# A change to a kernel

A Trainium2 kernel in Tile for eight cores. Each change is traced through the code before it is run; then its result is given, and at the end why.

## The inputs

From the reference program:

~~~python
kernel_name = 'mk_recurrent_d1_jaxref_r8_742706'
~~~

The reference program's inputs, by name, type and shape, before any split over the cores:

~~~text
L0_attn_hidden_states: bfloat16 [4, 512, 256]
L0_attn_in_proj_w: bfloat16 [1344, 256]
L0_attn_conv_w: bfloat16 [768, 4]
L0_attn_conv_b: bfloat16 [768]
L0_attn_dt_bias: bfloat16 [64]
L0_attn_A_log: bfloat16 [64]
L0_attn_D: bfloat16 [64]
L0_attn_norm_w: bfloat16 [512]
L0_attn_out_proj_w: bfloat16 [256, 512]
L0_ffn_w_gate_up: bfloat16 [2048, 256]
L0_ffn_w_proj: bfloat16 [256, 1024]
~~~

## The kernel

This version passes the check below.

~~~python
import numpy as np
import ml_dtypes
import concourse.bass as bass
from concourse import mybir
from concourse.libnrt import CoreAddress
from concourse.replica_groups import get_dma_mask_from_physical, logical_to_physical_core_id
BF = mybir.dt.bfloat16
F32 = mybir.dt.float32
ACT = mybir.ActivationFunctionType
OP = mybir.AluOpType
AX = mybir.AxisListType
G8 = [list(range(8))]
A8 = ("core_a", "core_b", "hbm")
def input_shard_spec():
    return {
        "L0_attn_hidden_states": (("core_a", "core_b"), None, None),
        "L0_ffn_w_gate_up": (A8, None),
        "L0_ffn_w_proj": (None, A8),
    }
LV = (64, 32, 16, 8, 4, 2)
def _route(arm, rank):
    base = arm.logical - arm.logical % 8
    src = logical_to_physical_core_id(arm.logical, arm.pa.node_id)
    dst = logical_to_physical_core_id(base + rank, arm.pa.node_id)
    a = CoreAddress.from_physical(dst)
    return {"pid": a.pnc, "routing_id": a.rid, "dma_engine_mask": get_dma_mask_from_physical(src, dst)}
def _decay_masks():
    k = np.arange(128)[:, None]
    s = np.arange(128)[None, :]
    c = [k > s]
    for m in LV[1:]:
        c.append((k > s) & (s % (2 * m) < m) & (k < 2 * m * (s // (2 * m)) + m))
    c.append((k == s + 1) & (s % 2 == 0))
    r = []
    for m in LV:
        t = np.arange(128)
        t = t[t % (2 * m) >= m][None, :]
        r.append((k >= 2 * m * (t // (2 * m)) + m) & (k <= t))
    r.append(k <= s)
    return np.concatenate(c + r, 1).astype(ml_dtypes.bfloat16)
def _pair_masks():
    s = np.arange(128)[:, None]
    t = np.arange(128)[None, :]
    c = [(s == t)]
    for m in LV[1:] + (1,):
        c.append((s // (2 * m) == t // (2 * m)) & (s % (2 * m) < m) & (t % (2 * m) >= m))
    return np.concatenate(c, 1).astype(ml_dtypes.bfloat16)
def kernel(tc, ins, outs):
    nc = tc.nc
    x_d = ins["L0_attn_hidden_states"]
    win_d = ins["L0_attn_in_proj_w"]
    cw_d = ins["L0_attn_conv_w"]
    cb_d = ins["L0_attn_conv_b"]
    out = outs[0]
    dm_d = nc.inline_tensor(_decay_masks(), name="dm_tab")
    pm_np = _pair_masks()
    pm_d = nc.inline_tensor(np.ascontiguousarray(pm_np[:, 128:]), name="pm_tab")
    id_np = np.concatenate([pm_np[:, :128], np.zeros((128, 1)), np.ones((128, 1))], 1).astype(ml_dtypes.bfloat16)
    id_d = nc.inline_tensor(id_np, name="id_tab")
    with tc.sbuf_pool(name="sb", bufs=1) as sb, tc.psum_pool(name="ps", bufs=4) as pp:
        def T(shape, dt, name):
            return sb.tile(shape, dt, name=name)
        def PS(shape=(128, 512), dt=F32, tag="pt"):
            return pp.tile(list(shape), dt, name=tag, tag=tag)
        wall = T([128, 8, 512], BF, "wall")
        wpj = T([128, 8, 256], BF, "wpj")
        Sx = T([128, 512], BF, "Sx")
        oall = [T([128, 8, 256], BF, f"oall{b}") for b in range(2)]
        with tc.manual_schedule():
            def load_w(eng, dst, g, q):
                eng.dma_start(
                    out=dst[64 * q:64 * q + 64, :, :],
                    in_=win_d[512 * g:512 * g + 512, :].rearrange("(h k q) d -> q h k d", k=4, q=2)[q],
                )
            xt = T([128, 4, 256], BF, "xt")
            nc.sync.dma_start(out=xt[:], in_=x_d[0].rearrange("(b p) d -> p b d", p=128))
            nc.scalar.preload_act_table_set("natural_log_exp_and_others")
            cwx = T([128, 4, 4], BF, "cwx")
            cwB = T([128, 2, 4], BF, "cwB")
            idt = T([128, 130], BF, "idt")
            nc.scalar.dma_start(out=idt[:], in_=id_d[:, :])
            winB = T([64, 5, 256], BF, "winB")
            winX = T([128, 4, 256], BF, "winX")
            winG = T([128, 4, 256], BF, "winG")
            nc.sync.dma_start(out=winB[:], in_=win_d[1024:1344, :].rearrange("(k p) d -> p k d", p=64))
            load_w(nc.sync, winX, 1, 0)
            load_w(nc.gpsimd, winX, 1, 1)
            for q in range(2):
                nc.gpsimd.dma_start(out=cwx[64 * q:64 * q + 64], in_=cw_d[0:512, :].rearrange("(h k q) i -> q h k i", k=4, q=2)[q])
            nc.gpsimd.dma_start(out=cwB[:], in_=cw_d[512:768, :].rearrange("(k p) i -> p k i", p=128))
            cbr = T([1, 768], BF, "cbr")
            nc.scalar.dma_start(out=cbr[:], in_=cb_d[:].unsqueeze(0))
            alog = T([128, 64], BF, "alog")
            nc.scalar.dma_start(out=alog[:], in_=ins["L0_attn_A_log"][:].unsqueeze(0).broadcast_to([128, 64]))
            dtb = T([1, 64], BF, "dtb")
            nc.scalar.dma_start(out=dtb[:], in_=ins["L0_attn_dt_bias"][:].unsqueeze(0))
            fw = T([128, 12, 64], BF, "fw")
            nc.sync.dma_start(out=fw[:, 0:8, :], in_=ins["L0_ffn_w_gate_up"].rearrange("(r p) (g e) -> p r g e", p=128, e=64))
            nc.sync.dma_start(out=fw[:, 8:12, :], in_=ins["L0_ffn_w_proj"].rearrange("(r p) (g e) -> p r g e", p=128, e=64))
            dm = T([128, 1408], BF, "dm")
            nc.sync.dma_start(out=dm[:], in_=dm_d[:, :])
            wout = T([128, 2, 512], BF, "wout")
            nc.sync.dma_start(out=wout[:], in_=ins["L0_attn_out_proj_w"].rearrange("(r p) c -> p r c", p=128))
            load_w(nc.sync, winG, 0, 0)
            load_w(nc.sync, winG, 0, 1)
            pm = T([128, 768], BF, "pm")
            nc.sync.dma_start(out=pm[:], in_=pm_d[:, :])
            cbB = T([128, 2], BF, "cbB")
            dsk = T([128, 64], BF, "dsk")
            nc.sync.dma_start(out=cbB[:], in_=cb_d[512:768].rearrange("(k p) -> p k", p=128))
            nc.sync.dma_start(out=dsk[:], in_=ins["L0_attn_D"][:].unsqueeze(0).broadcast_to([128, 64]))
            nw = T([128, 4], BF, "nw")
            for q in range(2):
                nc.sync.dma_start(out=nw[64 * q:64 * q + 64, :], in_=ins["L0_attn_norm_w"].rearrange("(h k q) -> q h k", k=4, q=2)[q])
            with tc.collective(replica_groups=G8, shared_outs=[wall[:], wpj[:], Sx[:], oall[0][:], oall[1][:]], sems=9) as cc:
                _body(nc, tc, sb, T, PS, cc, locals())
def _body(nc, tc, sb, T, PS, cc, L):
    (xt, idt, winB, winX, winG, cwx, cwB, cbB, dtb, alog, cbr, dm, fw, dsk, pm, wout, nw, wall, wpj, Sx, oall, out) = (
        L[n] for n in "xt idt winB winX winG cwx cwB cbB dtb alog cbr dm fw dsk pm wout nw wall wpj Sx oall out".split())
    sem_w, sem_p, sem_s, *sem_o = cc.sems
    V, P, A = nc.vector, nc.gpsimd, nc.scalar
    ident = idt[:, 0:128]
    def bc(ap, n):
        return ap.unsqueeze(1).broadcast_to([128, n, 64])
    def ph(ap):
        return ap.rearrange("s b (p h) -> s b p h", h=64)
    def ph1(ap):
        return ap.rearrange("s (p h) -> s p h", h=64)
    def wb(w2):
        return w2.unsqueeze(2).broadcast_to([128, 2, 8, 64])
    ep = T([128, 4], F32, "ep")
    V.memset(ep[:, 0:1], 1e-5)
    V.memset(ep[:, 1:2], float(np.finfo(np.float32).eps))
    mh = T([128, 2], F32, "mh")
    V.memset(mh[:], -0.5)
    ones = T([128, 256], BF, "ones")
    V.memset(ones[:], 1.0)
    def warm(n, tag="pt"):
        pwm = PS(tag=tag)
        for _ in range(n):
            nc.tensor.matmul(pwm[:, 0:256], lhsT=ones[:, 0:128], rhs=ones[:], start=True, stop=True)
    warm(15)
    pid_v = V.partition_id()
    half_v = pid_v % 2
    own = [nc.s_assert_within(half_v * 2 + b, 0, 3) for b in range(2)]
    def xown(b):
        return xt[:, bass.ds(own[b], 1), :].rearrange("p a d -> p (a d)") if b < 2 else xt[:, 1, :]
    st = T([128, 3, 6], F32, "st")
    mv = [T([128, n, 2], F32, f"mv{n}") for n in (2, 1)]
    rs = [T([128, n], F32, f"rs{n}") for n in (2, 1)]
    def rstd(i):
        rl = T([128, 2 - i], F32, f"rl{i}")
        A.activation(out=rl[:], in_=mv[i][:, :, 1], func=ACT.Ln, bias=ep[:, 0:1])
        A.activation(out=rs[i][:], in_=rl[:], func=ACT.Exp, scale=-0.5)
    for b in range(2):
        V.bn_stats(out=st[:, b, :], in_=xown(b))
    for b in range(2):
        V.bn_aggr(out=mv[0][:, b, :], in_=st[:, b, :])
    rstd(0)
    V.bn_stats(out=st[:, 2, :], in_=xown(2))
    V.bn_aggr(out=mv[1][:, 0, :], in_=st[:, 2, :])
    rstd(1)
    cwf = T([128, 6, 4], F32, "cwf")
    dgB = T([128, 2, 4, 128], BF, "dgB")
    dgX = [T([128, 4, 128], BF, f"dgX{k}") for k in range(4)]
    def diag(eng, k, i):
        o = dgB[:, k - 4, i, :] if k >= 4 else dgX[k][:, i, :]
        eng.tensor_scalar(out=o, in0=ident, scalar1=cwf[:, k, i:i + 1], scalar2=None, op0=OP.mult)
    flag = T([128, 1], F32, "flag")
    V.tensor_copy(flag[:], idt[:, bass.ds(128 + half_v, 1)])
    P.tensor_copy(cwf[:, 0:4], cwx[:])
    cbf = T([128, 2], F32, "cbf")
    xn = T([128, 3, 256], BF, "xn")
    rsh = T([128, 1], F32, "rsh")
    def normalize(b):
        V.tensor_scalar(out=xn[:, b, :], in0=xown(b), scalar1=mv[b // 2][:, b % 2, 0:1], scalar2=rsh[:] if b == 2 else rs[0][:, b:b + 1], op0=OP.subtract, op1=OP.mult)
    for b in range(2):
        normalize(b)
    V.tensor_tensor(out=rsh[:], in0=rs[1][:], in1=flag[:], op=OP.mult)
    V.tensor_copy(cwf[:, 4:6], cwB[:])
    normalize(2)
    for i in range(3):
        diag(V, 5, i)
    for i in range(4):
        diag(P, 3, i)
    for k in (2, 1):
        for i in range(4):
            diag(P, k, i)
    P.tensor_copy(cbf[:], cbB[:])
    diag(P, 0, 3)
    nwf = T([128, 4], F32, "nwf")
    P.tensor_copy(nwf[:], nw[:])
    absum = T([128, 12], F32, "absum")
    scb = T([128, 12], BF, "scb")
    rsc = T([128, 12], F32, "rsc")
    qr = T([128, 12, 64], BF, "qr")
    qw = T([128, 12, 64], BF, "qw")
    winT = T([128, 2, 512], BF, "winT")
    wgT = T([128, 2, 512], BF, "wgT")
    winBT = T([128, 2, 320], BF, "winBT")
    xnT = T([128, 2, 260], BF, "xnT")
    def copy(eng, out, in_):
        if eng is A:
            A.copy(out=out, in_=in_)
        else:
            eng.tensor_copy(out, in_)
    def w_tr(src, m, n, tag="pt", between=()):
        pt = PS((128, 2, 512), BF, tag)
        for k in range(n):
            if k < len(between):
                between[k]()
            for kd in range(2):
                nc.tensor.transpose(pt[:, kd, m * k:m * k + m], src[:, k, kd * 128:kd * 128 + 128], ident[0:m, 0:m])
        return pt
    ptB = w_tr(winB, 64, 5)
    A.copy(out=winBT[:], in_=ptB[:, :, 0:320])
    for i in range(4):
        A.activation(out=dgB[:, 0, i, :], in_=ident, func=ACT.Copy, scale=cwf[:, 4, i:i + 1])
    pt = PS((128, 2, 512), BF)
    def xn_tr(b):
        for kd in range(2):
            nc.tensor.transpose(pt[:, kd, b * 128:b * 128 + 128], xn[:, b, kd * 128:kd * 128 + 128], ident)
    def halo_tr():
        for kd in range(2):
            nc.tensor.transpose(pt[:, kd, 256:288], xn[96:128, 2, kd * 128:kd * 128 + 128], ident[96:128, 96:128])
    ptX = w_tr(winX, 128, 4, between=(lambda: xn_tr(0), lambda: xn_tr(1), halo_tr))
    pz = PS((128, 2, 64), tag="py")
    nc.tensor.matmul(pz[:], lhsT=ones[0:1, 0:128], rhs=dtb[0:1, :].unsqueeze(1).broadcast_to([1, 2, 64]), start=True, stop=False)
    pcx = [PS(tag="py") for b in range(2)]
    def bias(b):
        nc.tensor.matmul(pcx[b][:], lhsT=ones[0:1, 0:128], rhs=cbr[0:1, 0:512].rearrange("o (h p) -> o p h", p=8), start=True, stop=False)
    bias(0)
    V.tensor_copy(xnT[:, :, 4:260], pt[:, :, 0:256])
    V.tensor_copy(xnT[:, :, 1:4], pt[:, :, 285:288])
    V.tensor_copy(winT[:], ptX[:])
    for b in range(2):
        for kd in range(2):
            nc.tensor.matmul(pz[:, b, :], lhsT=xnT[:, kd, 4 + 128 * b:132 + 128 * b], rhs=winBT[:, kd, 256:320], start=False, stop=b == 1 and kd == 1)
    az = T([128, 2, 64], F32, "az")
    A.activation(out=az[:], in_=pz[:], func=ACT.Abs)
    eA = T([128, 64], F32, "eA")
    A.activation(out=eA[:], in_=alog[:], func=ACT.Exp)
    ez = T([128, 2, 64], F32, "ez")
    A.activation(out=ez[:], in_=az[:], func=ACT.Exp, scale=-1.0)
    lz = T([128, 2, 64], F32, "lz")
    A.activation(out=lz[:], in_=ez[:], func=ACT.Ln, bias=1.0)
    xbB = T([128, 2, 260], BF, "xbB")
    xbX = T([128, 4, 260], BF, "xbX")
    pxk = {}
    def proj(k):
        px = pxk[k] = PS()
        for kd in range(2):
            lhsT = winBT[:, kd, 128 * (k - 4):128 * (k - 3)] if k >= 4 else winT[:, kd, 128 * k:128 * k + 128]
            nc.tensor.matmul(px[:, 0:259], lhsT=lhsT, rhs=xnT[:, kd, 1:260], start=kd == 0, stop=kd == 1)
    def proj_out(k, eng):
        copy(eng, xbB[:, k - 4, 1:260] if k >= 4 else xbX[:, k, 1:260], pxk[k][:, 0:259])
    proj(5)
    proj(4)
    for k in range(4):
        if k == 3:
            bias(1)
        proj(k)
    proj_out(5, V)
    proj_out(4, V)
    for k in range(4):
        proj_out(k, A)
    dtf = T([128, 2, 64], F32, "dtf")
    dt = T([128, 2, 64], BF, "dt")
    dA = T([128, 2, 2, 64], BF, "dA")
    V.scalar_tensor_tensor(out=dtf[:], in0=pz[:], scalar=0.0, in1=lz[:], op0=OP.max, op1=OP.add)
    for q in range(2):
        V.scalar_tensor_tensor(out=dA[:, :, q, :], in0=dtf[:], scalar=-1.0, in1=bc(eA[:], 2), op0=OP.mult, op1=OP.mult)
    P.tensor_copy(dt[:], dtf[:])
    dA2 = dA[:, :, 0, :]
    wE = T([128, 2, 2, 64], BF, "wE")
    wL = T([128, 7, 2, 64], BF, "wL")
    sfx = dm[:, 0:128]
    pw = PS((128, 4, 128))
    nc.tensor.matmul(pw[:, 0, 0:64], lhsT=sfx, rhs=dA[:, 0, 0, :], start=True, stop=False)
    nc.tensor.matmul(pw[:, 0, 0:64], lhsT=ones[:, 0:128], rhs=dA[:, 1, 0, :], start=False, stop=True)
    nc.tensor.matmul(pw[:, 0, 64:128], lhsT=sfx, rhs=dA[:, 1, 0, :], start=True, stop=True)
    nc.tensor.matmul(pw[:, 1, 0:64], lhsT=sfx, rhs=dA[:, 0, 0, :], start=True, stop=True)
    nc.tensor.matmul(pw[:, 1, 64:128], lhsT=ones[:, 0:128], rhs=dA[:, 0, 0, :], start=True, stop=True)
    nc.tensor.matmul(pw[:, 2, :], lhsT=dm[0:64, 0:128], rhs=dA[0:64, :, 0, :], start=True, stop=True)
    nc.tensor.matmul(pw[:, 3, :], lhsT=dm[:, 128:256], rhs=dA2, start=True, stop=True)
    pw2 = PS((128, 4, 128))
    for j in range(4):
        nc.tensor.matmul(pw2[:, j, :], lhsT=dm[:, 128 * (j + 2):128 * (j + 3)], rhs=dA2, start=True, stop=True)
    pw3 = PS((128, 4, 128))
    nc.tensor.matmul(pw3[:, 0, :], lhsT=dm[:, 768:896], rhs=dA2, start=True, stop=True)
    pwt = []
    for b in range(2):
        p_ = PS(tag=("pt", "py")[b])
        nc.tensor.matmul(p_[:], lhsT=dA[:, b].rearrange("k q h -> k (q h)"), rhs=dm[:, 896:1408], start=True, stop=True)
        pwt.append(p_)
    A.activation(out=wE[:], in_=pw[:, 0:2, :].rearrange("p i (b h) -> p i b h", b=2), func=ACT.Exp)
    A.activation(out=wL[:, 0:2], in_=pw[:, 2:4, :].rearrange("p i (b h) -> p i b h", b=2), func=ACT.Exp)
    A.activation(out=wL[:, 2:6], in_=pw2[:].rearrange("p i (b h) -> p i b h", b=2), func=ACT.Exp)
    A.activation(out=wL[:, 6], in_=pw3[:, 0, :].rearrange("p (b h) -> p b h", b=2), func=ACT.Exp)
    wT = []
    for b in range(2):
        w_ = T([128, 512], BF, f"wT{b}")
        A.activation(out=w_[:], in_=pwt[b][:], func=ACT.Exp)
        wT.append(w_)
    A.preload_act_table_set("silu_and_others")
    MAGIC = 12582912.0
    V.tensor_reduce(out=absum[:], in_=fw[:], axis=AX.X, op=OP.add, apply_absolute_value=True)
    diag(V, 5, 3)
    V.tensor_scalar(out=scb[:], in0=absum[:], scalar1=1.0 / 64, scalar2=1e-8, op0=OP.mult, op1=OP.max)
    diag(V, 0, 0)
    V.reciprocal(out=rsc[:], in_=scb[:])
    diag(V, 0, 1)
    V.tensor_tensor(out=qr[:], in0=fw[:], in1=rsc[:].unsqueeze(2).broadcast_to([128, 12, 64]), op=OP.mult)
    diag(V, 0, 2)
    V.tensor_scalar(out=qr[:], in0=qr[:], scalar1=-1.0, scalar2=1.0, op0=OP.max, op1=OP.min)
    V.tensor_scalar(out=qr[:], in0=qr[:], scalar1=MAGIC, scalar2=-MAGIC, op0=OP.add, op1=OP.add)
    for gs in (slice(0, 8), slice(8, 12)):
        V.tensor_tensor(out=qw[:, gs], in0=qr[:, gs], in1=scb[:, gs].unsqueeze(2).broadcast_to([128, gs.stop - gs.start, 64]), op=OP.mult)
    BC = T([128, 2, 256], BF, "BC")
    pbc = PS((128, 2, 256), tag="py")
    BT, CT = BC[:, 0, :], BC[:, 1, :]
    for j in (1, 0):
        for i in range(4):
            nc.tensor.matmul(pbc[:, j, :], lhsT=dgB[:, j, i, :], rhs=xbB[:, j, 1 + i:257 + i], start=i == 0, stop=i == 3)
    xs = T([128, 2, 512], BF, "xs")
    ptq = PS((128, 8, 128), BF)
    qs = T([128, 768], BF, "qs")
    qf = qw[:].rearrange("p g e -> p (g e)")
    def tr_q(part):
        for i in (range(4), range(4, 6))[part]:
            kd, r = (i // 2, i % 2) if part == 0 else (0, 0)
            c = r * 256 + kd * 128 if part == 0 else 512 + (i - 4) * 128
            nc.tensor.transpose(ptq[:, i, :], qf[:, c:c + 128], ident)
    for b in range(2):
        for k in (3, 2, 1, 0):
            for i in range(4):
                nc.tensor.matmul(pcx[b][:, 128 * k:128 * k + 128], lhsT=xbX[:, k, 1 + i + 128 * b:129 + i + 128 * b], rhs=dgX[k][:, i, :], start=False, stop=k == 0 and i == 3)
    tr_q(0)
    A.activation(out=xs[:, 0, :], in_=pcx[0][:], func=ACT.Silu)
    A.activation(out=BC[:, 1, :], in_=pbc[:, 1, :], func=ACT.Silu, bias=cbf[:, 1:2])
    A.activation(out=xs[:, 1, :], in_=pcx[1][:], func=ACT.Silu)
    A.activation(out=BC[:, 0, :], in_=pbc[:, 0, :], func=ACT.Silu, bias=cbf[:, 0:1])
    xdt = T([128, 2, 512], BF, "xdt")
    XE = T([128, 2, 512], BF, "XE")
    def state_in(b):
        V.tensor_tensor(out=ph1(XE[:, b, :]), in0=ph1(xdt[:, b, :]), in1=bc(wE[:, 0, b, :], 8), op=OP.mult)
    def x_dt(b):
        V.tensor_tensor(out=ph1(xdt[:, b, :]), in0=ph1(xs[:, b, :]), in1=bc(dt[:, b, :], 8), op=OP.mult)
    x_dt(0)
    V.tensor_copy(qs[:, 0:512], ptq[:, 0:4, :].rearrange("p a b -> p (a b)"))
    i_w = cc.remote_dma_broadcast_einops(wall[:], qs[:, 0:512], remote_sem=sem_w, repeat="R p f -> S p R f")
    state_in(0)
    x_dt(1)
    state_in(1)
    Xe = T([128, 512], BF, "Xe")
    P.tensor_tensor(out=ph1(Xe[:]), in0=ph1(xdt[:, 0, :]), in1=bc(wE[:, 1, 0], 8), op=OP.mult)
    woT = T([128, 4, 256], BF, "woT")
    pwo = PS((128, 4, 256), BF, "py")
    def tr_wo(r):
        for k in range(4):
            for q in range(2):
                nc.tensor.transpose(pwo[64 * q:64 * q + 64, k, r * 128:r * 128 + 128], wout[:, r, :].rearrange("m (h k q) -> m k q h", k=4, q=2)[:, k, q], ident)
    ptG = w_tr(winG, 128, 4)
    tr_q(1)
    tr_wo(0)
    pg = PS((128, 4, 128))
    nc.tensor.matmul(pg[:, 0:2, :], lhsT=BT[:, 0:128], rhs=CT, start=True, stop=True)
    nc.tensor.matmul(pg[:, 2, :], lhsT=BT[:, 128:256], rhs=CT[:, 128:256], start=True, stop=True)
    pb = PS((128, 2, 128), BF)
    for c in range(2):
        nc.tensor.transpose(pb[:, c, :], BT[:, 128 * c:128 * c + 128], ident)
    tr_wo(1)
    bc_ = T([128, 256], BF, "bc_")
    P.tensor_tensor(out=bc_[:], in0=BT, in1=CT, op=OP.mult)
    gd = T([128, 2], F32, "gd")
    Bt = T([128, 2, 128], BF, "Bt")
    Gs = T([128, 3, 128], BF, "Gs")
    Dx = T([128, 2, 512], BF, "Dx")
    A.copy(out=wgT[:], in_=ptG[:])
    A.copy(out=Gs[:], in_=pg[:, 0:3, :])
    A.copy(out=Bt[:], in_=pb[:])
    A.copy(out=qs[:, 512:768], in_=ptq[:, 4:6, :].rearrange("p a b -> p (a b)"))
    sg = T([128, 4, 256], BF, "sg")
    pgts = []
    for k2 in range(2):
        pgt = PS((128, 2, 256), tag="py")
        for k in range(2):
            for kd in range(2):
                nc.tensor.matmul(pgt[:, k, :], lhsT=wgT[:, kd, 256 * k2 + 128 * k:256 * k2 + 128 * k + 128], rhs=xnT[:, kd, 4:260], start=kd == 0, stop=kd == 1)
        pgts.append(pgt)
    def gate(k2):
        A.activation(out=sg[:, 2 * k2:2 * k2 + 2, :], in_=pgts[k2][:], func=ACT.Silu)
    gate(0)
    gate(1)
    psS = PS()
    for b in range(2):
        nc.tensor.matmul(psS[:], lhsT=Bt[:, b, :], rhs=XE[:, b, :], start=b == 0, stop=b == 1)
    Ss = T([128, 512], BF, "Ss")
    A.copy(out=Ss[:], in_=psS[:])
    for b in range(2):
        nc.tensor.matmul(pg[:, 3, b:b + 1], lhsT=bc_[:, 128 * b:128 * b + 128], rhs=ones[:, 0:1], start=True, stop=True)
    A.copy(out=gd[:], in_=pg[:, 3, 0:2])
    GM = [T([128, 6, 128], BF, f"GM{b}") for b in range(2)]
    wd = T([128, 2, 64], F32, "wd")
    wD = T([128, 2, 64], BF, "wD")
    junk = T([128, 4, 128], BF, "junk")
    def gmask(eng, b):
        eng.tensor_tensor(out=GM[b][:], in0=Gs[:, 2 * b, :].unsqueeze(1).broadcast_to([128, 6, 128]), in1=pm[:].rearrange("s (m t) -> s m t", t=128), op=OP.mult)
    X = [T([128, 2, 512], BF, f"X{j}") for j in range(7)]
    def build(j, eng):
        eng.tensor_tensor(out=ph(X[j][:]), in0=ph(xdt[:]), in1=wb(wL[:, j]), op=OP.mult)
    gmask(P, 1)
    build(6, P)
    for arm in tc.SwitchCoreId(engines=[mybir.EngineType.Pool], n=128):
        peer = _route(arm, (arm.logical % 8) ^ 1)
        assert peer["dma_engine_mask"].bit_count() == 16
        cc.remote_dma(Sx[:], Ss[:], remote_sem=sem_s, **peer)
    build(0, V)
    gmask(V, 0)
    build(1, V)
    build(2, V)
    build(3, V)
    build(4, V)
    def tsel(ap, m):
        return ap.rearrange("p k (n j) -> p k n j", j=2 * m)[:, :, :, m:2 * m]
    tt = {}
    def level_pair(j2, b):
        pj = PS((128, 2, 4, 64))
        for i in range(2):
            j = 2 * j2 + i
            m = LV[j]
            for k in range(4):
                if j == 0:
                    nc.tensor.matmul(pj[:, i, k, :], lhsT=X[0][0:64, b, 128 * k:128 * k + 128], rhs=Gs[0:64, 2 * b, 64:128], start=True, stop=True)
                else:
                    rhs = GM[b][:, j - 1, :].rearrange("s (n j) -> s n j", j=2 * m)[:, :, m:2 * m]
                    nc.tensor.matmul(pj[:, i, k, :].rearrange("c (n j) -> c n j", j=m), lhsT=X[j][:, b, 128 * k:128 * k + 128], rhs=rhs, start=True, stop=True)
        ev = sb.tile([128, 2, 4, 64], BF, name="ev", bufs=4)
        A.copy(out=ev[:], in_=pj[:])
        return ev
    def scale_pair(j2, b, ev):
        t_ = T([128, 2, 4, 64], BF, f"tt{j2}{b}")
        V.tensor_tensor(out=t_[:], in0=ev[:], in1=wT[b][:, 128 * j2:128 * j2 + 128].rearrange("c (i t) -> c i t", i=2).unsqueeze(2).broadcast_to([128, 2, 4, 64]), op=OP.mult)
        tt[j2, b] = t_
    hT = T([128, 8, 256], BF, "hT")
    hsq = T([128, 8, 256], BF, "hsq")
    def ffn(b, mm, mid=None):
        tk = slice(128 * b, 128 * b + 128)
        pgu = PS((128, 4, 128), tag="py" if (b, mm) in ((0, 0), (0, 1)) else "pt")
        for i, src in enumerate((mm, 4 + mm)):
            for j in range(2):
                for kd in range(2):
                    nc.tensor.matmul(pgu[:, 2 * i + j, :], lhsT=wall[:, src, kd * 256 + j * 128:kd * 256 + j * 128 + 128], rhs=xnT[:, kd, 4 + 128 * b:132 + 128 * b], start=kd == 0, stop=kd == 1)
        u = sb.tile([128, 2, 128], BF, name="u", bufs=3)
        A.activation(out=u[:], in_=pgu[:, 0:2, :], func=ACT.Silu)
        if mid:
            mid()
        h_ = hT[:, 2 * mm:2 * mm + 2, tk]
        V.tensor_tensor(out=h_, in0=u[:], in1=pgu[:, 2:4, :], op=OP.mult)
    def square(b, mm, eng=None):
        h_ = hT[:, 2 * mm:2 * mm + 2, 128 * b:128 * b + 128]
        if eng is A:
            A.activation(out=hsq[:, 2 * mm:2 * mm + 2, 128 * b:128 * b + 128], in_=h_, func=ACT.Square)
            return
        P.tensor_tensor(out=hsq[:, 2 * mm:2 * mm + 2, 128 * b:128 * b + 128], in0=h_, in1=h_, op=OP.mult)
    pys = {}
    def y_first(b):
        py = pys[b] = PS((128, 4, 128), tag="py")
        for k in range(4):
            ck = slice(128 * k, 128 * k + 128)
            nc.tensor.matmul(py[:, k, :], lhsT=Dx[:, b, ck], rhs=ident, start=k == 0, stop=False)
            nc.tensor.matmul(py[:, k, :].rearrange("c (n j) -> c n j", j=2)[:, :, 1], lhsT=X[6][:, b, ck], rhs=GM[b][:, 5, :].rearrange("s (n j) -> s n j", j=2)[:, :, 1], start=False, stop=False)
    def y_add(j2, b, js=None):
        for j in js or (2 * j2, 2 * j2 + 1):
            nc.tensor.matmul(tsel(pys[b][:], LV[j]), lhsT=ident, rhs=tt[j2, b][:, j % 2].rearrange("c k (n j) -> c k n j", j=LV[j]), start=False, stop=False)
    for b in range(2):
        P.tensor_scalar(out=wd[:, b, :], in0=dtf[:, b, :], scalar1=gd[:, b:b + 1], scalar2=None, op0=OP.mult)
        P.tensor_tensor(out=wD[:, b, :], in0=wd[:, b, :], in1=dsk[:], op=OP.add)
        P.tensor_tensor(out=ph1(Dx[:, b, :]), in0=ph1(xs[:, b, :]), in1=bc(wD[:, b, :], 8), op=OP.mult)
    ev00 = level_pair(0, 0)
    ev01 = level_pair(0, 1)
    scale_pair(0, 0, ev00)
    cc.wait_inc(sem_w, i_w, acquire=[wall[:]])
    ffn(0, 0)
    build(5, V)
    ffn(0, 1)
    scale_pair(0, 1, ev01)
    ev10 = level_pair(1, 0)
    ev11 = level_pair(1, 1)
    scale_pair(1, 0, ev10)
    scale_pair(1, 1, ev11)
    i_p = cc.remote_dma_broadcast_einops(wpj[:], qs[:, 512:768], remote_sem=sem_p, repeat="R p f -> S p R f")
    ffn(0, 2)
    for mm in range(2):
        square(0, mm)
    ev20 = level_pair(2, 0)
    scale_pair(2, 0, ev20)
    cc.wait_inc(sem_s, 16, acquire=[Sx[:]])
    cc.wait_inc(sem_p, i_p, acquire=[wpj[:]])
    Sp = T([128, 2, 512], BF, "Sp")
    A.activation(out=Sp[:, 0, :], in_=Sx[:], func=ACT.Copy, scale=flag[:, 0:1])
    V.tensor_tensor(out=ph1(Sp[:, 1, :]), in0=ph1(Sp[:, 0, :]), in1=bc(wE[:, 1, 1], 8), op=OP.mult)
    ffn(0, 3)
    ev21 = level_pair(2, 1)
    y_first(0)
    for j2 in range(3):
        y_add(j2, 0)
    t0, hgs, pos, t1s = [], [], [], []
    vv = T([128, 4], F32, "vv")
    iv = T([128, 4], F32, "iv")
    gg = T([128, 2, 256], F32, "gg")
    def add_level(j, b, eng=V):
        o = tsel(t0[b][:], LV[j])
        eng.tensor_tensor(out=o, in0=o, in1=tt[j // 2, b][:, j % 2].rearrange("c k (n j) -> c k n j", j=LV[j]), op=OP.add)
    def prev_y(b):
        p0 = PS((128, 4, 128))
        for k in range(4):
            if b == 1:
                nc.tensor.matmul(p0[:, k, :], lhsT=Xe[:, 128 * k:128 * k + 128], rhs=Gs[:, 1, :], start=k == 0, stop=False)
        for k in range(4):
            nc.tensor.matmul(p0[:, k, :], lhsT=Sp[:, b, 128 * k:128 * k + 128], rhs=CT[:, 128 * b:128 * b + 128], start=b == 0, stop=b == 0 or k == 3)
        return p0
    def prev_scale(b, p0, eng=V):
        t_ = T([128, 4, 128], BF, f"t0{b}")
        eng.tensor_tensor(out=t_[:], in0=p0[:], in1=wT[b][:, 384:512].unsqueeze(1).broadcast_to([128, 4, 128]), op=OP.mult)
        t0.append(t_)
    def y_out(b):
        nc.tensor.matmul(pys[b][:], lhsT=ident, rhs=t0[b][:], start=False, stop=True)
    def hg_out(b):
        hg = T([128, 4, 128], BF, f"hg{b}")
        V.tensor_tensor(out=hg[:], in0=pys[b][:], in1=sg[:, :, 128 * b:128 * b + 128], op=OP.mult)
        hgs.append(hg)
    pf = [PS((128, 2, 256), tag="py") for b in range(2)]
    def down(b, ms):
        for m in ms:
            nc.tensor.matmul(pf[b][:, 0, :], lhsT=hT[:, m, 128 * b:128 * b + 128], rhs=wpj[:, m, :], start=m == 0, stop=m == 7)
    def power(i):
        P.tensor_tensor(out=iv[:, i:i + 1], in0=vv[:, i:i + 1], in1=mh[:, 0:1], op=OP.pow)
    def ffn_norm(b):
        pq = PS((128, 2, 256))
        for m in range(8):
            nc.tensor.matmul(pq[:, 0, 0:1], lhsT=hsq[:, m, 128 * b:128 * b + 128], rhs=ones[:, 0:1], start=m == 0, stop=m == 7)
        return pq
    def ffn_power(b, pq):
        V.tensor_scalar(out=vv[:, b:b + 1], in0=pq[:, 0, 0:1], scalar1=1.0 / 1024, scalar2=float(np.finfo(np.float32).eps), op0=OP.mult, op1=OP.add)
        power(b)
    def y_norm(b):
        pgr = PS((128, 4, 128))
        for k in range(4):
            nc.tensor.matmul(pgr[:, 0, :], lhsT=hgs[b][:, k, :], rhs=hgs[b][:, k, :], start=k == 0, stop=k == 3)
        V.tensor_tensor_reduce(out=junk[:, 2 + b, :], in0=pgr[:, 0, :], in1=ident, scale=1.0 / 512, scalar=1e-5, op0=OP.mult, op1=OP.add, accum_out=vv[:, 2 + b:3 + b])
        power(2 + b)
    def y_norm_sq(b):
        hq = T([128, 4, 128], BF, f"hq{b}")
        A.activation(out=hq[:], in_=hgs[b][:], func=ACT.Square)
        pgr = PS((128, 4, 128))
        for k in range(4):
            nc.tensor.matmul(pgr[:, 0, 0:1], lhsT=hq[:, k, :], rhs=ones[:, 0:1], start=k == 0, stop=k == 3)
        V.tensor_scalar(out=vv[:, 2 + b:3 + b], in0=pgr[:, 0, 0:1], scalar1=1.0 / 512, scalar2=1e-5, op0=OP.mult, op1=OP.add)
        power(2 + b)
    def y_proj(b):
        po = PS((128, 2, 256))
        for k in range(4):
            nc.tensor.matmul(po[:, 0, :], lhsT=hgs[b][:, k, :], rhs=woT[:, k, :], start=k == 0, stop=k == 3)
        pos.append(po)
    def ffn_out(b):
        A.activation(out=gg[:, b, :], in_=pf[b][:, 0, :], func=ACT.Silu, scale=iv[:, b:b + 1])
    def finish_a(b):
        t1 = T([128, 256], BF, f"t1{b}")
        V.scalar_tensor_tensor(out=t1[:], in0=pos[b][:, 0, :], scalar=iv[:, 2 + b:3 + b], in1=gg[:, b, :], op0=OP.mult, op1=OP.mult)
        t1s.append(t1)
    def finish_b(b):
        o_t = T([128, 256], BF, f"o_t{b}")
        V.tensor_tensor(out=o_t[:], in0=t1s[b][:], in1=xown(b), op=OP.add)
        cuts = ((0, 64, 128), (0, 40, 72, 104, 128))[b]
        for h in range(len(cuts) - 1):
            rows = slice(cuts[h], cuts[h + 1])
            i_o = cc.remote_dma_broadcast_einops(oall[b][rows], o_t[rows], remote_sem=sem_o[2 * b + h], repeat="R p f -> S p R f")
            cc.wait_inc(sem_o[2 * b + h], i_o, acquire=[oall[b][rows]])
            (nc.scalar if b == 1 and h % 2 else nc.sync).dma_start(out=out.rearrange("b (h t p) d -> p t (b h) d", p=128, t=2, h=2)[rows, b], in_=oall[b][rows])
    square(0, 2, A)
    square(0, 3, A)
    for k in range(4):
        A.activation(out=woT[:, k, :], in_=pwo[:, k, :], func=ACT.Copy, scale=nwf[:, k:k + 1])
    p00 = prev_y(0)
    p01 = prev_y(1)
    prev_scale(0, p00)
    scale_pair(2, 1, ev21)
    prev_scale(1, p01)
    add_level(4, 1, P)
    ffn(1, 0, lambda: (y_out(0), hg_out(0)))
    down(0, range(8))
    q0 = ffn_norm(0)
    add_level(0, 1)
    ffn_power(0, q0)
    y_proj(0)
    add_level(1, 1)
    add_level(2, 1)
    y_norm_sq(0)
    square(1, 0, A)
    ffn_out(0)
    add_level(3, 1)
    finish_a(0)
    ffn(1, 1)
    square(1, 1)
    finish_b(0)
    ffn(1, 2)
    ffn(1, 3)
    square(1, 2, A)
    square(1, 3, A)
    y_first(1)
    y_add(2, 1, (5,))
    y_out(1)
    down(1, range(4))
    hg_out(1)
    down(1, range(4, 5))
    q1 = ffn_norm(1)
    ffn_power(1, q1)
    down(1, range(5, 6))
    y_norm(1)
    down(1, range(6, 8))
    ffn_out(1)
    y_proj(1)
    finish_a(1)
    finish_b(1)
~~~

## The check

Each version is built for the chip and then run in the instruction-level simulator with its race detector on. The run must end, and the outputs must be finite and agree with the reference within bounds. A version can fail by a data race, a semaphore race, a deadlock, NaN or inf, wrong values, a read of memory that it has not written, or a refusal by the build. The simulator fills memory that was never written with NaN and refuses most reads of bytes that still belong to an earlier tile. Tile gives a tile its slot at its first write; tiles of one tag take their slots in the order in which the code first writes them, while other ready work may be reordered; a deadlock over slots is found when the kernel is built.

## Change 1, to the kernel above

~~~diff
--- before.py
+++ after.py
@@ -187,7 +187,6 @@
         for i in range(4):
             diag(P, k, i)
     P.tensor_copy(cbf[:], cbB[:])
-    diag(P, 0, 3)
     nwf = T([128, 4], F32, "nwf")
     P.tensor_copy(nwf[:], nw[:])
     absum = T([128, 12], F32, "absum")
@@ -293,6 +292,7 @@
         p_ = PS(tag=("pt", "py")[b])
         nc.tensor.matmul(p_[:], lhsT=dA[:, b].rearrange("k q h -> k (q h)"), rhs=dm[:, 896:1408], start=True, stop=True)
         pwt.append(p_)
+    A.activation(out=dgX[0][:, 3, :], in_=ident, func=ACT.Copy, scale=cwf[:, 0, 3:4])
     A.activation(out=wE[:], in_=pw[:, 0:2, :].rearrange("p i (b h) -> p i b h", b=2), func=ACT.Exp)
     A.activation(out=wL[:, 0:2], in_=pw[:, 2:4, :].rearrange("p i (b h) -> p i b h", b=2), func=ACT.Exp)
     A.activation(out=wL[:, 2:6], in_=pw2[:].rearrange("p i (b h) -> p i b h", b=2), func=ACT.Exp)
@@ -336,6 +336,7 @@
             for i in range(4):
                 nc.tensor.matmul(pcx[b][:, 128 * k:128 * k + 128], lhsT=xbX[:, k, 1 + i + 128 * b:129 + i + 128 * b], rhs=dgX[k][:, i, :], start=False, stop=k == 0 and i == 3)
     tr_q(0)
+    tr_q(1)
     A.activation(out=xs[:, 0, :], in_=pcx[0][:], func=ACT.Silu)
     A.activation(out=BC[:, 1, :], in_=pbc[:, 1, :], func=ACT.Silu, bias=cbf[:, 1:2])
     A.activation(out=xs[:, 1, :], in_=pcx[1][:], func=ACT.Silu)
@@ -349,8 +350,8 @@
     x_dt(0)
     V.tensor_copy(qs[:, 0:512], ptq[:, 0:4, :].rearrange("p a b -> p (a b)"))
     i_w = cc.remote_dma_broadcast_einops(wall[:], qs[:, 0:512], remote_sem=sem_w, repeat="R p f -> S p R f")
+    x_dt(1)
     state_in(0)
-    x_dt(1)
     state_in(1)
     Xe = T([128, 512], BF, "Xe")
     P.tensor_tensor(out=ph1(Xe[:]), in0=ph1(xdt[:, 0, :]), in1=bc(wE[:, 1, 0], 8), op=OP.mult)
@@ -361,7 +362,6 @@
             for q in range(2):
                 nc.tensor.transpose(pwo[64 * q:64 * q + 64, k, r * 128:r * 128 + 128], wout[:, r, :].rearrange("m (h k q) -> m k q h", k=4, q=2)[:, k, q], ident)
     ptG = w_tr(winG, 128, 4)
-    tr_q(1)
     tr_wo(0)
     pg = PS((128, 4, 128))
     nc.tensor.matmul(pg[:, 0:2, :], lhsT=BT[:, 0:128], rhs=CT, start=True, stop=True)
@@ -371,7 +371,6 @@
         nc.tensor.transpose(pb[:, c, :], BT[:, 128 * c:128 * c + 128], ident)
     tr_wo(1)
     bc_ = T([128, 256], BF, "bc_")
-    P.tensor_tensor(out=bc_[:], in0=BT, in1=CT, op=OP.mult)
     gd = T([128, 2], F32, "gd")
     Bt = T([128, 2, 128], BF, "Bt")
     Gs = T([128, 3, 128], BF, "Gs")
@@ -397,9 +396,6 @@
         nc.tensor.matmul(psS[:], lhsT=Bt[:, b, :], rhs=XE[:, b, :], start=b == 0, stop=b == 1)
     Ss = T([128, 512], BF, "Ss")
     A.copy(out=Ss[:], in_=psS[:])
-    for b in range(2):
-        nc.tensor.matmul(pg[:, 3, b:b + 1], lhsT=bc_[:, 128 * b:128 * b + 128], rhs=ones[:, 0:1], start=True, stop=True)
-    A.copy(out=gd[:], in_=pg[:, 3, 0:2])
     GM = [T([128, 6, 128], BF, f"GM{b}") for b in range(2)]
     wd = T([128, 2, 64], F32, "wd")
     wD = T([128, 2, 64], BF, "wD")
@@ -416,6 +412,7 @@
         assert peer["dma_engine_mask"].bit_count() == 16
         cc.remote_dma(Sx[:], Ss[:], remote_sem=sem_s, **peer)
     build(0, V)
+    V.tensor_tensor(out=bc_[:], in0=BT, in1=CT, op=OP.mult)
     gmask(V, 0)
     build(1, V)
     build(2, V)
@@ -474,6 +471,9 @@
         for j in js or (2 * j2, 2 * j2 + 1):
             nc.tensor.matmul(tsel(pys[b][:], LV[j]), lhsT=ident, rhs=tt[j2, b][:, j % 2].rearrange("c k (n j) -> c k n j", j=LV[j]), start=False, stop=False)
     for b in range(2):
+        nc.tensor.matmul(pg[:, 3, b:b + 1], lhsT=bc_[:, 128 * b:128 * b + 128], rhs=ones[:, 0:1], start=True, stop=True)
+    A.copy(out=gd[:], in_=pg[:, 3, 0:2])
+    for b in range(2):
         P.tensor_scalar(out=wd[:, b, :], in0=dtf[:, b, :], scalar1=gd[:, b:b + 1], scalar2=None, op0=OP.mult)
         P.tensor_tensor(out=wD[:, b, :], in0=wd[:, b, :], in1=dsk[:], op=OP.add)
         P.tensor_tensor(out=ph1(Dx[:, b, :]), in0=ph1(xs[:, b, :]), in1=bc(wD[:, b, :], 8), op=OP.mult)
@@ -481,8 +481,8 @@
     ev01 = level_pair(0, 1)
     scale_pair(0, 0, ev00)
     cc.wait_inc(sem_w, i_w, acquire=[wall[:]])
+    build(5, V)
     ffn(0, 0)
-    build(5, V)
     ffn(0, 1)
     scale_pair(0, 1, ev01)
     ev10 = level_pair(1, 0)
@@ -494,11 +494,11 @@
     for mm in range(2):
         square(0, mm)
     ev20 = level_pair(2, 0)
-    scale_pair(2, 0, ev20)
     cc.wait_inc(sem_s, 16, acquire=[Sx[:]])
     cc.wait_inc(sem_p, i_p, acquire=[wpj[:]])
     Sp = T([128, 2, 512], BF, "Sp")
-    A.activation(out=Sp[:, 0, :], in_=Sx[:], func=ACT.Copy, scale=flag[:, 0:1])
+    V.tensor_scalar(out=Sp[:, 0, :], in0=Sx[:], scalar1=flag[:, 0:1], scalar2=None, op0=OP.mult)
+    scale_pair(2, 0, ev20)
     V.tensor_tensor(out=ph1(Sp[:, 1, :]), in0=ph1(Sp[:, 0, :]), in1=bc(wE[:, 1, 1], 8), op=OP.mult)
     ffn(0, 3)
     ev21 = level_pair(2, 1)
@@ -616,9 +616,8 @@
     down(1, range(4, 5))
     q1 = ffn_norm(1)
     ffn_power(1, q1)
-    down(1, range(5, 6))
     y_norm(1)
-    down(1, range(6, 8))
+    down(1, range(5, 8))
     ffn_out(1)
     y_proj(1)
     finish_a(1)
~~~

### Trace

1. The hunks, in diff order.
 - `diag(P, 0, 3)` goes; an ACT Copy now writes `dgX[0][:, 3, :]`, placed before the `wE` Exp.
 - `tr_q(1)` moves to just after `tr_q(0)`: `ptq[:, 4:6]`, tag pt.
 - `x_dt(1)` moves ahead of `state_in(0)`: `xdt`, `XE`.
 - `bc_` moves from Pool to V, after `build(0, V)`.
 - The two `pg[:, 3, b]` matmuls and the `gd` copy move to just before the `wd` loop.
 - `build(5, V)` precedes `ffn(0, 0)`.
 - `Sp[:, 0]` moves from ACT to V, and `scale_pair(2, 0)` follows it.
 - `down(1, 5..7)` follows `y_norm(1)`.

2. Is the new `dgX[0]` slice written before it is read, from valid bytes? Its scale is `cwf[:, 0, 3:4]`, fp32 [128,1], written by `P.tensor_copy(cwf[:, 0:4], cwx[:])`. `ident` arrived by DMA and was already used by the transposes. The reader is the `pcx` loop at k=0, i=3, written later; the V slices 0..2 are disjoint. The product is the one `diag` forms. Copy is a filler in every table set according to the Trainium skill's ScalarE page, so its place before the Exps and before the `silu_and_others` preload does no harm. It waits on nothing downstream.

3. Does the earlier `tr_q(1)` read complete data? It takes `qf[:, 512:768]`, that is `qw[:, 8:12]`, written by the second pass of `for gs in (...)` on V, before the conv matmuls in the code. `ptq` is [128,8,128] bf16, 2048 bytes, one bank. Blocks 4 and 5 do not overlap 0..3, and each transpose is complete by itself, so cleared bits lose no sum. V's copy of 0:4 and ACT's copy of 4:6 both come later and depend on their transposes. V's quantisation does not wait for `pcx`, so PE has no cycle here.

4. `x_dt(1)` ahead of `state_in(0)`: `state_in(0)` reads `xdt[:, 0]`, written by `x_dt(0)`; `x_dt(1)` reads `xs[:, 1]`, whose Silu is written before it. `XE` and `Xe` get the same values.

5. Does `pg` now live so long that tag pt blocks? First-write order is ptq, ptG, pg, pb, psS, pj00, pj01, with four slots. psS takes ptG's slot after the `wgT` copy. pj00 takes pb's slot after the `Bt` copy. pj01 takes ptq's slot after the `qs[:, 512:768]` copy. pg's slot is held until `A.copy(out=gd...)`. That copy now stands before `ev00 = level_pair(0, 0)`, thus still before pj01's writer on PE. No slot waits on later code.

6. Can the `gd` chain lock engines? V runs `build(0)`, needing `xdt` and `wL`, then `bc_`, needing the two `BC` Silus. PE runs psS, then the `bc_` matmuls, then the levels. ACT copies `Ss`, then `gd`, then the evictions. Pool sends `Ss`, then reads `gd` for `wd`. V's `bc_` depends on none of the later ACT, PE or Pool work. The column starts in `pg[:, 3]` clear only bits; `pg[:, 0:3]` is already finished and copied to `Gs`, and nothing resumes accumulating there. Both operands of `bc_` start at partition 0, so the different-quadrant V hazard does not arise.

7. `build(5, V)` writes `X[5]` from `xdt` and `wL[:, 5]`; its first reader is `level_pair(2, b)`, later. `ffn(0, 0)` neither reads nor writes it.

8. Does V read `Sx` only after arrival? The `tensor_scalar` follows `cc.wait_inc(sem_s, 16, acquire=[Sx[:]])`, and the acquire names the buffer rather than an engine: `wall` is acquired likewise for PE. `flag` is fp32 [128,1] and V-written. Multiplying by 0 or 1 gives the same bf16. `Sp[:, 1]` follows on V with a tracked dependence.
 Could V stalling on `Sx` stop the peer? The peer's send needs only its own `Ss`, made before either core's wait.

9. `scale_pair(2, 0)` is later. Among four ev slots, ev20 holds ev00's and ev21 takes ev01's, which `scale_pair(0, 1)` frees earlier. `tt[2, 0]` is first read in `y_add(2, 0)`, after it. `ffn(0, 3)` in pt takes pj10's slot, freed by an ACT copy, so it does not need V's delayed work; its `u` slot is freed by `ffn(0, 0)`'s multiply.

10. `down(1, range(5, 8))` continues `pf[1]`: start at m=0, stop at m=7, order 0..4, 5, 6, 7. `y_norm(1)` starts its own group in `pgr`, a pt bank, while `pf[1]` is in py, so no bits of `pf[1]` are cleared. `hgs[1]` comes from `hg_out(1)`, earlier. `ffn_out(1)` still follows m=7. The pt order pq, pgr, po is unchanged.

11. No fault was found. The riskiest new access is V's read of `Sx`, closed by the acquire on `Sx[:]`; next is the longer life of `pg`, closed by the `gd` copy standing before `level_pair(0, 0)`. The forecast is a pass. How `wait_inc` carries its acquire is not printed, which leaves a small doubt.

Verdict before the run: it passes the check (chance of passing: 90 in 100).

### Result

The version passed the check.

## Why change 1 passed

A near version read memory that it had not written, or went out of bounds:

~~~text
concourse.bass_interp.WorkerFailure: Worker process crashed during simulation: 1 (exit code 1), 2 (exit code 1), 3 (exit code 1), 4 (exit code 1), 5 (exit code 1), 6 (exit code 1), 7 (exit code 1), 8 (exit code 1)
Worker 1 raised RuntimeError: Attempt to read data for sbuf tensor bc__463 (id: 78) accessed memory that's uninitialized
(The other workers' errors are in this exception's `raised`, and on stderr.)
~~~

From that version to this one:

~~~diff
--- before.py
+++ after.py
@@ -397,7 +397,4 @@
     Ss = T([128, 512], BF, "Ss")
     A.copy(out=Ss[:], in_=psS[:])
-    for b in range(2):
-        nc.tensor.matmul(pg[:, 3, b:b + 1], lhsT=bc_[:, 128 * b:128 * b + 128], rhs=ones[:, 0:1], start=True, stop=True)
-    A.copy(out=gd[:], in_=pg[:, 3, 0:2])
     GM = [T([128, 6, 128], BF, f"GM{b}") for b in range(2)]
     wd = T([128, 2, 64], F32, "wd")
@@ -474,4 +471,7 @@
         for j in js or (2 * j2, 2 * j2 + 1):
             nc.tensor.matmul(tsel(pys[b][:], LV[j]), lhsT=ident, rhs=tt[j2, b][:, j % 2].rearrange("c k (n j) -> c k n j", j=LV[j]), start=False, stop=False)
+    for b in range(2):
+        nc.tensor.matmul(pg[:, 3, b:b + 1], lhsT=bc_[:, 128 * b:128 * b + 128], rhs=ones[:, 0:1], start=True, stop=True)
+    A.copy(out=gd[:], in_=pg[:, 3, 0:2])
     for b in range(2):
         P.tensor_scalar(out=wd[:, b, :], in0=dtf[:, b, :], scalar1=gd[:, b:b + 1], scalar2=None, op0=OP.mult)
~~~

The change moves the write of `bc_` from Pool to the vector queue, much later in the code, after `build(0, V)`. The place most easily broken is its reader: two matmuls take `bc_` as `lhsT`, and they used to stand right after `A.copy(out=Ss[:], in_=psS[:])`, which is before the new write.

In the near version they still stood there. Its message says that a read of sbuf tensor `bc__463` met uninitialized memory, and the lines that differ are only those matmuls and the `gd` copy. The deciding rule comes from the message and the check: in straight code such as this, a read that the code places before the tile's first write finds unwritten bytes, or bytes that still belong to an earlier tile, because no earlier write of the tile exists for it to depend on.

This version puts the two matmuls and `A.copy(out=gd[:], in_=pg[:, 3, 0:2])` just before the loop that computes `wd`. That is after `V.tensor_tensor(out=bc_[:], in0=BT, in1=CT, op=OP.mult)` and before Pool reads `gd`. In the kernel before the change, the Pool write of `bc_` stood ahead of the matmuls, which protected them.

The later reader also keeps `pg` alive longer, but its last reader is still ahead of `ev00 = level_pair(0, 0)`, so a later `pj` can take that slot.

On a chip. No chip run of this version is shown, and a pass in the simulator leaves that open.

The trace in hindsight. The forecast was right. Step 6 carries the decision: V makes `bc_`, then PE runs "the `bc_` matmuls", with nothing earlier on V waiting on PE's or ACT's later work. It did not set the write's place in the code against the matmuls' old place, and step 11 ranked `Sx` and `pg` as the riskiest, so the near version's fault was closed only in passing.

Step 8 is false in "needs only its own `Ss`": the send also stands in the code behind `gmask(P, 1)` and `build(6, P)` on Pool. Neither reads `Sx`, so its conclusion stands.

Step 5's slot count is right on recount: psS, pj00 and pj01 follow ptG, pb and ptq, while pg is held until the `gd` copy. Step 11's doubt closes: the wait only declares a count, and later reads of the acquired buffer wait for it.

To carry over. When a tile's producer moves to another engine and later in the code, check that every reader, here two matmuls, and the copy that reads their result still stand behind the new write. Then recheck that the reader's PSUM tile is released before the tag's next first write needs its slot.
